# A change to a kernel

A Trainium2 kernel in raw Bass for eight cores. Each change is traced through the code before it is run; then its result is given, and at the end why.

## The inputs

The reference program's inputs, by name, type and shape, before any split over the cores:

~~~text
x: float32 [64, 64, 64, 32]
L0_conv_w1r: float32 [32, 32, 16, 16, 16]
L0_conv_w1i: float32 [32, 32, 16, 16, 16]
L0_conv_w2r: float32 [32, 32, 16, 16, 16]
L0_conv_w2i: float32 [32, 32, 16, 16, 16]
L0_conv_w3r: float32 [32, 32, 16, 16, 16]
L0_conv_w3i: float32 [32, 32, 16, 16, 16]
L0_conv_w4r: float32 [32, 32, 16, 16, 16]
L0_conv_w4i: float32 [32, 32, 16, 16, 16]
L1_conv_grid: float32 [12]
L1_conv_W: float32 [32, 8]
L2_conv_W: float32 [4, 3, 3, 32, 32]
L2_conv_b: float32 [4, 32]
L3_conv_W: float32 [32, 32, 32, 32]
~~~

## The kernel

This version passes the check below. Parts that the changes do not touch are left out, as marked.

~~~python
from contextlib import ExitStack
import concourse.bass as bass
from concourse import mybir
F32 = mybir.dt.float32
BF16 = mybir.dt.bfloat16
ALU = mybir.AluOpType
ACT = mybir.ActivationFunctionType
AX_X = mybir.AxisListType.X
D = H = W = 64
C = 32
G = 16
PAIR = 2
NP = D // PAIR
CORES = 8
OWN = D // CORES
OP = OWN // PAIR
PARTS = 2
PART_PAIRS = OP // PARTS
M = 16
KH = 2 * M
KHP = M + 1
KW = M
M3 = 32
KNOTS, BASES, ORDER = 12, 8, 3
# ... lines 25 to 35 left out
    def sb(self, name, shape, dt=F32):
        return self.ctx.enter_context(self.nc.sbuf_tensor(f"{self.tag}_{name}", shape, dt, side=self.side))
    def ps(self, name, cols=512):
        return self.ctx.enter_context(self.nc.psum_tensor(f"{self.tag}_{name}", [128, cols], F32))
    def sem(self, name):
        return self.ctx.enter_context(self.nc.semaphore(f"{self.tag}_{name}"))
# ... lines 42 to 97 left out
def row_variance_tensor(pe, st, i):
    pe.wait_ge(st.s_sq, i + 1)
    for d2 in range(PAIR):
        ins = pe.matmul(st.pv[:, d2 * 32:d2 * 32 + 32], st.var[:, d2, :],
# ... lines 102 to 110 left out
        self.avg_in = pl.sem("avg_in")
        self.minus_mean = [pl.sb(f"minus_mean{p}", [128, G]) for p in range(2)]
        self.dev = pl.sb("dev", [128, G, 2])
        self.dev2 = pl.sb("dev2", [128, G, 2])
        self.sq2 = pl.sb("sq2", [128, G, 2])
        self.ve = pl.sb("ve", [128, 2, G])
        self.turned = [pl.sb(f"turned{p}", [128, PAIR * G]) for p in range(2)]
        self.root = [pl.sb(f"root{p}", [128, PAIR]) for p in range(4)]
        self.rstd = pl.sb("rstd", [128, PAIR, 2 * G])
        self.mhalf = pl.sb("mhalf", [128, PAIR])
        self.avg = pl.sb("avg", [128, 128])
        self.pmv = pl.ps("pmv")[:, 0:2 * G]
        self.s_bn, self.s_ms, self.s_pmv = pl.sem("s_bn"), pl.sem("s_ms"), pl.sem("s_pmv")
        self.s_mean, self.s_dev, self.s_dev2 = pl.sem("s_mean"), pl.sem("s_dev"), pl.sem("s_dev2")
        self.s_sq2, self.s_sq = pl.sem("s_sq2"), pl.sem("s_sq")
        self.s_ve, self.s_turn, self.s_root = pl.sem("s_ve"), pl.sem("s_turn"), pl.sem("s_root")
        self.s_rstd, self.s_mh = pl.sem("s_rstd"), pl.sem("s_mh")
class Layer0:
    QUARTER = NP // 4
    RING, EARLY = 5, 4
    FIRST = RING + 2
    PIECES = 4
    ZBUFS = 4
    def __init__(self, nc, ctx, once, weights):
# ... lines 135 to 141 stand in the diff
        self.w_in = [pl.sem(f"w_in{p}") for p in range(self.FIRST)]
        self.fd, self.ed = pl.sb("fd", [128, 128]), pl.sb("ed", [128, 2, 128])
# ... lines 144 to 169 stand in the diff
        turn, slot = divmod(half - self.FIRST, self.RING)
        return slot, (half - self.FIRST if turn == 0 else half - self.RING), turn + 2
    def weights_of(self, half):
        slot = self.place(half)[0]
        return self.once[slot - self.RING] if slot >= self.RING else self.w_buf[slot]
    def load_weights(self, eng, half):
        eng.dma_start(self.weights_of(half)[:, :], self.weights[half]).then_inc(self.w_in[self.place(half)[0]], 16)
    def load_piece(self, eng, half, piece):
        eng.dma_start(self.weights_of(half)[piece::self.PIECES], self.weights[half][piece::self.PIECES]
                      ).then_inc(self.w_in[self.place(half)[0]], 16)
# ... lines 180 to 186 stand in the diff
        last, (once, turned) = l0.w_buf[l0.EARLY], l0.once
        X = [once[:, 0:ROW], once[:, ROW:2 * ROW], last[:, 0:ROW], last[:, ROW:2 * ROW], pl.sb("x4", [128, ROW])[:]]
# ... lines 189 to 195 stand in the diff
        P_z = [[pl.ps(f"pz{p}{half}") for half in range(2)] for p in range(2)]
        st = ForwardStats(pl)
        s_const = pl.sem("const")
        x_in = [pl.sem(f"x_in{p}") for p in range(BUFS)]
        z_out = l0.z_out
        s_xn = {"act": pl.sem("xn_act"), "pool": pl.sem("xn_pool")}
        s_h, s_rows, s_w, s_z = pl.sem("h"), pl.sem("rows"), pl.sem("w"), pl.sem("z")
        xv = x.rearrange("(n d) h w c -> n h d (w c)", d=PAIR)
        block = ctx.enter_context(nc.Block())
        STEPS = NP + 3
# ... lines 206 to 222 stand in the diff
                sp.dma_start(X[s % BUFS], xv[s]).then_inc(x_in[s % BUFS], 16)
            load(0)
            sp.dma_start(st.avg[:], consts["avg"]).then_inc(st.avg_in, 16)
            load(1)
            for dst, name in ((fh, "fh0"), (fw, "fw0")):
                sp.dma_start(dst[:], consts[name]).then_inc(s_const, 16)
            load(2)
            for s in range(STEPS):
                if s + 3 < NP:
                    if s + 3 >= BUFS:
                        for e in s_xn.values():
                            sp.wait_ge(e, s + 3 - BUFS + 1)
                    load(s + 3)
                if s == 4:
                    for dst, name in ((l0.fd, "fd0"), (l0.ed, "ed0"), (l0.diag, "diag8")):
                        sp.dma_start(dst[:], consts[name]).then_inc(l0.tables_in, 16)
                if NP - 2 <= s <= NP:
                    for e in s_xn.values():
                        sp.wait_ge(e, NP - 3)
                    for piece in ((0,), (1,), (2, 3))[s - NP + 2]:
                        l0.load_piece(sp, l0.EARLY, piece)
                if s == NP + 1:
                    for e in s_xn.values():
                        sp.wait_ge(e, NP)
                    l0.load_piece(sp, l0.RING, 0)
                if s >= 3:
# ... lines 249 to 267 stand in the diff
            def keep_rows(n, b):
                lo, hi = BANKS[b]
                act.wait_ge(s_h, len(BANKS) * n + b + 1)
                if b == 0 and n >= 2:
                    act.wait_ge(s_w, n - 1)
                act.activation(rows[n % 2][:, lo:hi].rearrange("p g r n -> p (g r n)"),
                               P_h[b][:, 0:(hi - lo) * 2 * PAIR * KHP], ACT.Copy).then_inc(s_rows, 1)
            for s in range(NP + 1):
                if s >= 1:
                    keep_rows(s - 1, 0)
                if s < NP:
                    act.wait_ge(st.s_mean, s + 1)
                    if s >= 2:
                        act.wait_ge(s_h, len(BANKS) * (s - 1))
                    for g in range(ON_ACT):
                        ins = act.activation(XN[s % 2][:, g * 128:g * 128 + 128].rearrange("p (c w) -> p c w", c=2),
                                             X[s % BUFS].rearrange("p (w g c) -> p g c w", g=G, c=2)[:, g],
                                             ACT.Identity, bias=st.minus_mean[s % 2][:, g:g + 1])
                    ins.then_inc(s_xn["act"], 1)
                if s >= 1:
                    keep_rows(s - 1, 1)
                    keep_rows(s - 1, 2)
            store(act, NP - 1, (1,))
        @block.gpsimd
        def _(pool):
# ... lines 293 to 296 left out
                pool.tensor_tensor(st.root[n % 4][:], st.turned[n % 2][:, 0:PAIR], st.mhalf[:], ALU.pow).then_inc(st.s_root, 1)
            pool.memset(st.mhalf[:], -0.5).then_inc(st.s_mh, 1)
            pool.wait_ge(st.s_mh, 1)
            for n in range(NP):
                pool.wait_ge(st.s_mean, n + 1)
                if n >= 2:
                    pool.wait_ge(s_h, len(BANKS) * (n - 1))
                pool.tensor_tensor(XN[n % 2][:, ON_ACT * 128:].rearrange("p (g c w) -> p g c w", c=2, w=W),
                                   X[n % BUFS].rearrange("p (w g c) -> p g c w", g=G, c=2)[:, ON_ACT:],
                                   st.minus_mean[n % 2][:, ON_ACT:].unsqueeze(2).unsqueeze(3)
                                   .broadcast_to([128, G - ON_ACT, 2, W]), ALU.add).then_inc(s_xn["pool"], 1)
                if n >= 1:
                    root(n - 1)
            root(NP - 1)
        @block.vector
        def _(dve):
            def spectra(m):
                p = m % ZBUFS
                dve.wait_ge(st.s_root, m + 1)
                if m >= 1:
                    dve.wait_ge(s_z, 2 * m)
                for d2 in range(PAIR):
                    dve.transpose(st.rstd[:, d2], st.root[m % 4][:, d2:d2 + 1].broadcast_to([128, 2 * G])
                                  ).then_inc(st.s_rstd, 1)
# ... lines 321 to 329 stand in the diff
            for s in range(STEPS):
                k, m = s - 1, s - 3
                if s < NP:
                    dve.wait_ge(x_in[s % BUFS], 16 * (s // BUFS + 1))
                    xg = X[s % BUFS].rearrange("p (w g c) -> p g w c", g=G, c=2)
                    for g in range(G):
                        ins = dve.bn_stats(st.bn[s % 2][:, g, :], xg[:, g])
                    ins.then_inc(st.s_bn, 1)
                    dve.wait_ge(st.s_bn, s + 1)
                    dve.tensor_tensor(st.sums[:, 0], st.bn[s % 2][:, :, 1], st.bn[s % 2][:, :, 4], ALU.add).then_inc(st.s_ms, 1)
                if m >= 0:
                    spectra(m)
                if s <= NP:
                    dve.wait_ge(st.s_pmv, s + 1)
                if s < NP:
                    dve.tensor_tensor(st.dev[:, :, :], st.bn[s % 2][:, :, 1::3], st.pmv[:, 0:G].unsqueeze(2).broadcast_to([128, G, 2]),
                                      ALU.subtract).then_inc(st.s_dev, 1)
                if 0 <= k < NP:
                    if k >= 1:
                        dve.wait_ge(st.s_turn, k)
                    dve.tensor_scalar(st.ve[:], st.pmv[:, G:2 * G].unsqueeze(1).broadcast_to([128, 2, G]), 1.0 / W, EPS,
                                      ALU.mult, ALU.add).then_inc(st.s_ve, 1)
                if s < NP:
# ... lines 353 to 355 left out
                if 0 <= k < NP:
# ... lines 357 to 360 left out
                if s < NP:
# ... lines 362 to 370 left out
        def _(pe):
            pe.wait_ge(st.avg_in, 16)
            def averages(s):
                lo, hi = (0 if s < NP else G), (2 * G if s >= 1 else G)
                if s < NP:
# ... lines 376 to 382 left out
                pe.matmul(st.pmv[:, lo:hi], st.avg[:, :], st.sums[:].rearrange("p a g -> p (a g)")[:, lo:hi],
                          start=True, stop=True).then_inc(st.s_pmv, 1)
            def over_h(n, b):
# ... lines 386 to 390 left out
                lo, hi = BANKS[b]
                width = 2 * PAIR * KHP
                for g in range(lo, hi):
                    ins = pe.matmul(P_h[b][:, (g - lo) * width:(g - lo + 1) * width], XN[n % 2][:, g * 128:g * 128 + 128],
                                    fh[:, :], start=True, stop=True)
                ins.then_inc(s_h, 1)
            def over_w(n):
                pe.wait_ge(s_rows, len(BANKS) * (n + 1))
                if n >= 2:
                    pe.wait_ge(s_z, 2 * (n - 1))
                for half in range(2):
                    for ri in range(2):
                        ins = pe.matmul(P_z[n % 2][half][:, 0:8 * PAIR * KHP], fw[:, ri, :],
                                        rows[n % 2][:, half * 8:half * 8 + 8, ri], start=(ri == 0), stop=(ri == 1))
                ins.then_inc(s_w, 1)
            for s in range(NP + 2):
                if s <= NP:
                    averages(s)
                if s == 1:
                    pe.wait_ge(s_const, 32)
                if 1 <= s <= NP:
                    over_h(s - 1, 0)
                if s >= 2:
                    over_w(s - 2)
# ... lines 415 to 425 stand in the diff
        R = [pl.sb(f"r{p}", [128, 4, 2, C]) for p in range(2)]
        Y = [(pl, Places(nc, ctx, "B", side="right"))[p].sb(f"y{p}", [128, 2, 4, 4, C]) for p in range(2)]
        P_d = pl.ps("pd", 2 * 512)
        P_m = [pl.ps(f"pm{p}", 2 * 512) for p in range(2)]
        P_y = [pl.ps(f"py{p}") for p in range(2)]
        s_zero = [pl.sem(f"zero{p}") for p in range(2)]
        s_turned, s_f, s_mm, s_cross = pl.sem("turned"), pl.sem("f"), pl.sem("mm"), pl.sem("cross")
        s_r, s_b, s_y = pl.sem("r"), pl.sem("b"), pl.sem("y")
# ... lines 434 to 440 stand in the diff
            eng.wait_ge(s_f, kw + 1)
            if kw < 2:
                eng.wait_ge(s_zero[kw], 1)
            else:
                eng.wait_ge(s_mm, 4 * (kw - 1))
            for k4 in (share, 2 + share):
                for rq in range(4):
                    role, q = divmod(rq, 2)
                    to = (2 * q + role) * 32
                    copy(SZ[kw % 2][to:to + 32, k4, :, :, q, :], banks[k4 * 32:k4 * 32 + 32, :, rq]
# ... lines 451 to 458 stand in the diff
            for u in range(l0.FIRST, HALVES):
                before = l0.place(u)[1]
                sp.wait_ge(s_mm, before + 1)
                l0.load_weights(sp, u)
                if u == l0.FIRST + 2 * l0.RING:
                    keep.spread_taps(sp)
                if before > l0.RING:
                    for dst, src, sem in others[0:4]:
                        sp.dma_start(dst, src).then_inc(sem, 16)
                    others = others[4:]
# ... lines 469 to 481 stand in the diff
        @block.scalar
        def _(act):
            def copy(dst, src):
                return act.activation(dst, src, ACT.Copy)
            def keep_rows(t):
                kw, hh = divmod(t, 2)
                g, p = kw // 4, kw // 4 % 2
                act.wait_ge(s_b, t + 1)
                if g >= 2 and t % 8 == 0:
                    act.wait_ge(y_out[p], 64)
                copy(Y[p][:, hh, :, kw % 4], P_y[t % 2][:, 0:128].rearrange("p (k o) -> p k o", k=4)).then_inc(s_y, 1)
                if t % 8 == 7:
                    act.wait_ge(s_y, t + 1)
# ... lines 495 to 502 stand in the diff
                    operands(act, copy, 0, t // 2 + 1)
                if t >= 1:
                    keep_rows(t - 1)
            keep_rows(TILES - 1)
            for p in range(2):
                act.wait_ge(y_out[p], 128)
        @block.vector
        def _(dve):
            def sums(t, half):
                u = 2 * t + half
                dve.wait_ge(s_mm, u + 1)
                if u >= 1:
                    dve.wait_ge(s_r, u)
                dve.tensor_tensor(cross[:], P_m[half][:, :].rearrange("p (n b) -> p n b", b=8),
                                  l0.diag[:].unsqueeze(1).broadcast_to([128, 128, 8]), ALU.mult).then_inc(s_cross, 1)
                dve.wait_ge(s_cross, u + 1)
                if t >= 2:
                    dve.wait_ge(s_b, t - 1)
# ... lines 521 to 529 stand in the diff
                sums(t, 0)
                if t % 2 == 0 and t // 2 + 1 < KW:
                    operands(dve, lambda d, s: dve.tensor_copy(d, s), 1, t // 2 + 1)
                sums(t, 1)
                keep.make(dve, t)
# ... lines 535 to 541 stand in the diff
                for kg in range(KH // 4):
                    ins = pe.matmul(P_d[:, kg * 128:kg * 128 + 128],
                                    T[:, 4 * kg:4 * kg + 4].rearrange("p h c -> p (h c)"), l0.fd[:, :],
                                    start=True, stop=True)
                ins.then_inc(s_f, 1)
            def products(t, half):
                u = 2 * t + half
                kw, hh = divmod(t, 2)
                if hh == 0:
                    for e in range(2):
                        pe.wait_ge(s_keep[e], 8 * kw + 4 * (half + 1))
                pe.wait_ge(*l0.loaded(u))
                if u >= 2:
                    pe.wait_ge(s_cross, u - 1)
                w = l0.weights_of(u)[:].rearrange("p (k g s f) -> p k g s f", k=2, g=4, s=2)
                for k2 in range(2):
                    for s in range(2):
                        at = k2 * 512 + s * 256
                        for kg in range(4):
                            ins = pe.matmul(P_m[half][kg * 32:kg * 32 + 32, at:at + 256],
                                            SZ[kw % 2][:, 2 * half + k2, hh * 4 + kg, 2 * s:2 * s + 2]
                                            .rearrange("p r q b -> p (r q b)"), w[:, k2, kg, s],
                                            start=True, stop=True, tile_position=(0, kg * 32))
                ins.then_inc(s_mm, 1)
# ... lines 566 to 574 left out
            for t in range(TILES):
                products(t, 0)
                if t % 2 == 0 and t // 2 + 1 < KW:
# ... lines 578 to 582 left out
class LayerConstants:
    KG = KNOTS // 4
    def __init__(self, nc, ctx, while_made, consts, params):
        pl, tmp = Places(nc, ctx, "K", side="right"), Places(nc, while_made, "M", side="right")
        KG = self.KG
        self.consts, self.params = consts, params
# ... lines 589 to 615 left out
    def loads(self):
# ... lines 617 to 623 left out
        for dst, name in ((self.gh, "gh0"), (self.gw, "gw0"), (self.fh, "fh3"), (self.fw, "fw3"), (self.ident, "ident"),
                          (self.gavg, "gavg"), (self.gsum, "gsum"), (self.avg, "avg"), (self.var, "var"), (self.dc, "dc3")):
            jobs.append((dst[:], self.consts[name], self.s_const))
# ... lines 627 to 656 left out
    def conv_taps(self, dve):
# ... lines 658 to 662 left out
        for g in range(4):
            rows = slice(g * C, g * C + C)
            for dw in range(3):
                ins = dve.tensor_copy(self.WC[rows, :, g + 2 - dw, :], taps[rows, :, dw, :])
# ... lines 667 to 669 left out
    def conv_middle(self, dve):
        taps, rows = self.wsum[:].rearrange("q (a b o) -> q a b o", a=3, b=3), slice(3 * C, 4 * C)
# ... lines 672 to 676 left out
        places = self.BR[rows, :].rearrange("q (w c) -> q w c", c=C)
        for n, (lo, hi) in enumerate(((0, 1), (1, 17), (17, 18))):
            self.link(dve, dve.tensor_scalar(places[:, lo:hi], self.whole[rows, n].unsqueeze(1).broadcast_to([C, hi - lo, C]),
                                             -0.5, None, ALU.mult))
    def conv_bias(self, dve):
        for part in range(3):
            left_over = self.BT if part == 0 else self.rest
            self.link(dve, dve.tensor_copy(self.piece[:], left_over[:]))
            rows = slice(part * C, part * C + 1)
            self.link(dve, dve.tensor_copy(self.BR[rows, :].rearrange("q (w c) -> q w c", c=C),
                                 self.piece[rows, :].unsqueeze(1).broadcast_to([1, 18, C])))
            self.link(dve, dve.tensor_tensor(self.rest[:], left_over[:], self.piece[:], ALU.subtract))
    def knot_products(self, dve):
# ... lines 690 to 692 left out
        def gap(a, b):
            lo = KNOTS * a + b
            return flat[:, lo:lo + (KNOTS + 1) * (BASES - 1) + 1:KNOTS + 1]
# ... lines 696 to 715 left out
    def spline_weights(self, dve):
        mid = self.gk[:, MID:MID + 1]
        for k in range(4):
            rows, knots = slice(k * C, k * C + C), slice(k * self.KG, (k + 1) * self.KG)
            self.link(dve, dve.tensor_scalar(self.rel[rows], self.gk[rows, knots], mid[rows], None, ALU.subtract))
            self.link(dve, dve.tensor_scalar(self.far[rows], self.rel[rows], -1.0 if k < 2 else 1.0, None, ALU.mult))
            for g in range(self.KG):
                knot = k * self.KG + g
                self.link(dve, dve.tensor_scalar(self.CB[rows, g], self.ident[rows, rows], self.coef[rows, knot:knot + 1],
                                                 1.0 if k < 2 else -1.0, ALU.mult, ALU.mult))
                self.link(dve, dve.tensor_scalar(self.CA[rows, g], self.ident[rows, rows], self.coef[rows, knot:knot + 1],
                                                 self.far[rows, g:g + 1], ALU.mult, ALU.mult))
# ... lines 728 to 730 left out
def phase_images(nc, x, keep, conv3_w, images_dram, spectra3_dram, mixed_dram, out):
    with ExitStack() as ctx:
        pl = Places(nc, ctx, "C")
        KG = keep.KG
        gh, gw, fh, fw, ident, gavg, gsum = keep.gh, keep.gw, keep.fh, keep.fw, keep.ident, keep.gavg, keep.gsum
        SG, WC, BR, ones, CA, CB = keep.SG, keep.WC, keep.BR, keep.ones, keep.CA, keep.CB
        low, high, shut, dc = keep.low, keep.high, keep.shut, keep.dc
        mid, f0, slope0 = keep.gk[:, MID:MID + 1], keep.f0, keep.slope0
# ... lines 739 to 747 left out
        hw = pl.sb("rows", [128, 4 * 512])
        Z = [pl.sb(f"z{p}", [128, G, PAIR * M3]) for p in range(2)]
# ... lines 750 to 753 left out
        st = RowStats(pl, P_s, keep.avg, keep.var)
# ... lines 755 to 772 left out
        z_out = [pl.sem(f"z_out{p}") for p in range(2)]
# ... lines 774 to 781 left out
        first_in, first_pool = [[pl.sem(f"{name}{b}") for b in range(4)] for name in ("first_in", "first_pool")]
# ... lines 783 to 791 left out
        TURNS, GROUPS = M3 // 4, M3 // 8
# ... lines 793 to 812 left out
        def first(i):
            return i == 0
        def last(i):
# ... lines 816 to 820 left out
        for i in range(OP):
            if not end(i):
                TAKEN.append(("back0", i + 2, 2))
            if not first(i):
# ... lines 825 to 827 left out
            if last(i):
                TAKEN.append(("mix3", 0, 2))
            if not first(i):
                TAKEN.append(("spectra3", i - 1, 2))
        TAKEN += [("mix3", 2, 2), ("rows3", OP - 1, 4), ("spectra3", OP - 1, 2)]
        TURN_OF = {(what, i): sum(t[2] for t in TAKEN[:at]) for at, (what, i, _) in enumerate(TAKEN)}
# ... lines 834 to 856 left out
        def copied(eng, i, b):
            if i == 0:
                eng.wait_ge(first_in[b], 16 * (11 if b == 0 else ON_SP))
# ... lines 860 to 863 left out
        def copies(eng, i, lo, hi, at, cols, sem):
            for k, w4 in [divmod(n, 4) for n in range(lo, hi)]:
                eng.dma_start(TT[k * C:k * C + C, w4, at:at + cols], XT[i % 3][w4 * C:w4 * C + C, at:at + cols]
                              ).then_inc(sem, 16)
        def store_z(eng, i, p, channels):
# ... lines 869 to 871 left out
            for c2 in channels:
                for ri in range(2):
                    lo = c2 * 64 + ri * 32
                    at = i % PART_PAIRS * PAIR * M3
                    eng.dma_start(spectra3_dram[i // PART_PAIRS, :, :, c2, ri, at:at + PAIR * M3],
                                  Z[p][lo:lo + 32]).then_inc(z_out[p], 16)
        def load_spectra3(eng, e, u, turns, bands):
            for p in range(2):
                eng.wait_ge(z_out[p], 64 * (e + 1))
# ... lines 881 to 883 left out
        def store_mixed(eng, e, rows):
# ... lines 885 to 890 left out
            for j in rows:
                eng.dma_start(dst3[e, j], GS[e][j * 32:j * 32 + 32].rearrange("q s t o -> q s (t o)")
                              ).then_inc(mixed_out[e], 16)
        def load_mixed(eng, i, images):
            eng.wait_ge(mixed_out[i // PART_PAIRS], 16 * 4)
            at = i % PART_PAIRS * PAIR
            for d2 in images:
                for ri in range(2):
                    eng.dma_start(IM3[i][d2 * 64 + ri * 32:d2 * 64 + ri * 32 + 32].rearrange("p (k n) -> p k n", k=4),
                                  mixed_dram[i // PART_PAIRS, :, :, ri, at + d2]).then_inc(im3_in[i], 16)
        @block.sync
        def _(sp):
            def load(i):
                if later(i):
                    sp.wait_ge(ring, bank_of("turn", i - 2, 3)[2])
                for d2 in range(PAIR):
                    sp.dma_start(IM[i % 2][d2 * 64:d2 * 64 + 64], images_dram[i * PAIR + d2].rearrange("r k f -> (r k) f")
# ... lines 908 to 921 left out
            for b in range(4):
                copies(sp, 0, 0, 6 if b == 0 else ON_SP, b * 512, 512, first_in[b])
# ... lines 924 to 933 left out
            for d2 in range(PAIR):
                sp.wait_ge(s_y, 4 * OP)
                sp.dma_start(gh[d2 * 64:d2 * 64 + 64], keep.consts["gh3"]).then_inc(table3_in, 16)
            sp.dma_start(gw3[:], keep.consts["gw3"]).then_inc(table3_in, 16)
# ... lines 938 to 960 left out
        def _(pool):
            pool.memset(st.mhalf[:, :, :], -0.5).then_inc(st.s_mh, 1)
            pool.wait_ge(st.s_mh, 1)
            def channel_root(i):
                pool.wait_ge(s_ve1, i + 1)
                if not first(i):
# ... lines 967 to 986 left out
            for i in range(OP):
                if not last(i):
# ... lines 989 to 993 left out
                if not first(i):
# ... lines 995 to 997 left out
        def _(act):
            def rows_back(i):
                for l in range(2):
                    k, before, use = bank_of("back0", i, l)
                    act.wait_ge(ring, use)
                    if l == 0 and not first(i):
# ... lines 1004 to 1014 left out
            def rows3(i, parts):
                for l in parts:
                    k, before, use = bank_of("rows3", i, l)
                    act.wait_ge(ring, use)
                    if l == 0 and not first(i):
# ... lines 1020 to 1026 left out
            def square(i, n):
                if n >= 4 or not first(i):
# ... lines 1029 to 1044 left out
            def rows3_back(i):
                for b2 in range(2):
# ... lines 1047 to 1049 left out
                    for d2 in range(PAIR):
                        act.activation(AI3[i % 2][:, 8 * b2:8 * b2 + 8].rearrange("q g (h d) -> q (g h) d", d=PAIR)
                                       [:, :, d2], H3[b2][d2][:, :], ACT.Copy).then_inc(s_ai3, 1)
# ... lines 1053 to 1056 left out
            copies(act, 0, 6, 11, 0, 512, first_in[0])
            turned(1, (0, 1, 2, 3))
            for i in range(OP):
                for n in range(TILES):
# ... lines 1061 to 1063 left out
                    if n in (5, 6, 7) and not first(i):
                        after_conv(i - 1, {5: (0,), 6: (1, 2), 7: (3,)}[n])
                    if n in (9, 10) and not first(i):
# ... lines 1067 to 1069 left out
                    if n == 11 and last(i):
# ... lines 1071 to 1086 left out
        def _(dve):
# ... lines 1088 to 1096 left out
            def normalise(i):
# ... lines 1098 to 1101 left out
                for d2 in range(PAIR):
                    for half in range(2):
                        ins = dve.bn_stats(bn1[:, d2, half * 6:half * 6 + 6], xi[:, d2, half * 8:half * 8 + 8])
# ... lines 1105 to 1125 left out
            def scale_in(i):
# ... lines 1127 to 1135 left out
                for d2 in range(PAIR):
                    dve.tensor_scalar(xi[:, d2], xi[:, d2], middle[:, d2:d2 + 1], rstd1[:, d2:d2 + 1],
                                      ALU.subtract, ALU.mult).then_inc(s_tn, 1)
            def spectra(i):
                p = i % 2
                if later(i):
                    dve.wait_ge(z_out[p], 64 * (i // 2))
# ... lines 1143 to 1146 left out
                for l in range(2):
                    k, before, use = bank_of("spectra3", i, l)
                    dve.wait_ge(ring, use)
                    dve.tensor_tensor(Z[p][:, l * 8:l * 8 + 8].rearrange("q g (d h) -> q g d h", d=PAIR),
# ... lines 1151 to 1153 left out
            def clamp(i, n):
# ... lines 1155 to 1157 left out
                if n >= 3 or not first(i):
# ... lines 1159 to 1161 left out
            def add_spline(i, b):
# ... lines 1163 to 1169 left out
                for d2 in range(PAIR):
                    dve.scalar_tensor_tensor(ub[:, d2], ui[:, d2], slope[p][:, d2:d2 + 1], xi[:, d2], ALU.add,
                                             ALU.mult).then_inc(s_ub, 1)
                dve.wait_ge(s_sum, TILES * i + KG * b + KG)
                for d2 in range(PAIR):
                    dve.wait_ge(s_ub, 8 * i + 2 * b + d2 + 1)
                    dve.scalar_tensor_tensor(xi[:, d2], fi[:, d2], level[p][:, d2:d2 + 1], ub[:, d2], ALU.add, ALU.add,
                                             accum_out=sum2[:, b, d2:d2 + 1]).then_inc(s_x2, 1)
            def signs(i):
# ... lines 1179 to 1181 left out
                if not first(i):
# ... lines 1183 to 1198 left out
            for i in range(OP):
                if not first(i):
                    add_spline(i - 1, 3)
                if not last(i):
                    normalise(i + 1)
                if not first(i):
                    signs(i - 1)
                if not last(i):
# ... lines 1207 to 1210 left out
                if not last(i):
# ... lines 1212 to 1214 left out
                if not last(i):
# ... lines 1216 to 1219 left out
                if not first(i):
# ... lines 1221 to 1227 left out
                if not first(i):
# ... lines 1229 to 1232 left out
                if not first(i):
                    row_stats_end(dve, st, i - 1, (i - 1) % 2)
                if not last(i):
                    for n in range(3):
                        clamp(i + 1, n)
                if not first(i):
                    spectra(i - 1)
# ... lines 1240 to 1244 left out
            spectra(OP - 1)
# ... lines 1246 to 1256 left out
        def _(pe):
            def back0(i):
# ... lines 1259 to 1263 left out
                for g in range(8):
                    for ri in range(2):
                        for d2 in range(PAIR):
                            rows = slice(d2 * 64, d2 * 64 + 64)
                            ins = pe.matmul(PB[d2][ri * 64:ri * 64 + 64, g * 64:g * 64 + 64], IM[i % 2][rows, g::8],
                                            gh[rows, ri * 64:ri * 64 + 64], start=True, stop=True,
                                            tile_position=(d2 * 64, ri * 64))
                            if g == 7 and ri == 1:
# ... lines 1272 to 1283 left out
            def turn(i, blocks):
                if blocks[0] == 0:
                    pe.wait_ge(s_x1, 4 * i + 4)
                for b in blocks:
# ... lines 1288 to 1290 left out
                    for n in range(4):
                        at = (4 * b + n) * 128
                        ins = pe.transpose(PB[k][:, n * 128:n * 128 + 128], X[i % 2][:, at:at + 128], ident[:, :])
                    ins.then_inc(ring, 1)
            def mean1_tensor(i):
                pe.wait_ge(s_ms1, i + 1)
                if not first(i):
# ... lines 1298 to 1302 left out
            def conv(i, b):
                if b == 0:
                    pe.wait_ge(s_sg, i + 1)
                lo, bank = b * 512, block_bank("x3", i, b)
                for blk in range(max(4 * b - 1, 0), min(4 * b + 5, 16)):
                    c0 = max((4 * blk - 1) * C, lo)
                    c1 = min((4 * blk + 5) * C, lo + 512)
                    off = (4 * blk - 1) * C
                    for dh in range(3):
                        pe.matmul(bank[:, c0 - lo:c1 - lo], SG[:, blk, PAIR * dh:PAIR * dh + 128],
# ... lines 1313 to 1317 left out
            def forward3(i, parts):
                if parts[0] == 0:
                    pe.wait_ge(s_x3, 4 * i + 4)
                for l in parts:
                    k, before, use = bank_of("rows3", i, l)
                    pe.wait_ge(free[k], before)
                    for n in range(8):
                        at = (8 * l + n) * W
                        for ri in range(2):
                            ins = pe.matmul(PB[k][ri * 64:ri * 64 + 64, n * 64:n * 64 + 64], X3[i][:, at:at + W],
                                            fh[:, ri * 64:ri * 64 + 64], start=True, stop=True, tile_position=(0, ri * 64))
                    ins.then_inc(ring, 1)
            def forward3_w(i, l):
# ... lines 1331 to 1340 left out
                for d2 in range(PAIR):
                    ins = pe.matmul(PB[k][:, d2 * M3:512:PAIR * M3], dc[:, d2], st.ms[:, l * 8:l * 8 + 8],
                                    start=False, stop=True, skip_group_check=True)
                ins.then_inc(ring, 1)
            def turn_back(i, b):
                pe.wait_ge(s_x2, 8 * i + 2 * b + 2)
                block_free(pe, "x3", i, b)
                for n in range(4):
                    at = (4 * b + n) * 128
                    ins = pe.matmul(block_bank("x3", i, b)[:, n * 128:n * 128 + 128], XT[i % 3][:, at:at + 128], ident[:, :],
                                    start=(n == 0), stop=False, is_transpose=True, skip_group_check=True)
                ins.then_inc(s_t, 1)
            def add_up(i, n):
                b, g = n // KG, n % KG
                squared(pe, i, n)
                if g == 0 and (n > 0 or not first(i)):
# ... lines 1357 to 1362 left out
                if g == 0 and (n > 0 or not first(i)):
# ... lines 1364 to 1371 left out
            def mix3(e, u):
# ... lines 1373 to 1381 left out
                for t in range(2):
                    for h in range(M3):
                        at, row = (t * TURNS + h // 4) * C, h % 4 * 32
                        ins = pe.matmul(bank[row:row + 32, at:at + C],
                                        XD[:, 2 * u + t].rearrange("q k n h -> q (k n) h")[:, :, h], WD[2 * u + t][:, h],
                                        start=True, stop=True, tile_position=(0, row))
                ins.then_inc(s_mix if e else ring, 1)
            def over_h3(i, b2):
# ... lines 1390 to 1400 left out
                for g in range(8):
                    for ri in range(2):
                        for d2 in range(PAIR):
                            rows, part = slice(d2 * 64, d2 * 64 + 64), slice(ri * 64, ri * 64 + 64)
                            ins = pe.matmul(H3[b2][d2][part, g * 64:g * 64 + 64], IM3[i][rows, 8 * b2 + g::16],
                                            gh[rows, part], start=True, stop=True, tile_position=(d2 * 64, ri * 64))
                            if g == 7 and ri == 1:
# ... lines 1408 to 1429 left out
            for i in range(OP):
                for n in range(TILES):
                    add_up(i, n)
                    if n == 0 and not first(i):
# ... lines 1434 to 1436 left out
                    if n == 1 and not last(i):
                        mean1_tensor(i + 1)
                    if n == 1 and not first(i):
                        turn_back(i - 1, 1)
                        turn_back(i - 1, 2)
                    if n == 2 and not last(i):
                        variance1_tensor(i + 1)
                    if n == 2 and not first(i):
                        conv(i - 1, 0)
                    if n == 3 and not first(i):
                        conv(i - 1, 1)
                        conv(i - 1, 2)
                    if n == 4 and not first(i):
# ... lines 1450 to 1453 left out
                    if n in (6, 7) and not first(i):
                        forward3(i - 1, {6: (0, 1), 7: (2, 3)}[n])
                    if n == 8 and not first(i):
# ... lines 1457 to 1459 left out
                    if n in (8, 9) and last(i):
                        mix3(0, n - 8)
                    if n == 9 and not first(i):
                        row_variance_tensor(pe, st, i - 1)
                    if n == 10 and not first(i):
# ... lines 1465 to 1503 left out
def tables():
    import numpy as np
    kd = np.r_[0:M, -M:0]
    n = np.arange(D)
    full = 2 * D - 1
# ... lines 1509 to 1516 left out
    ch, sh = cis(np.arange(KHP), n, full)
    ck, sk = cis(np.r_[0:M, -1:-M - 1:-1], n, full)
    c, s = cis(kd, n, full)
    back = inverse_rows(c, s).reshape(2, 2, 2, M // 2, 2, D)
    depth_back = np.zeros((4, 2, 2, M // 2, 2, 4, 4, D))
    for kg in range(4):
        depth_back[kg, :, :, :, :, kg, :2] = back.transpose(0, 2, 3, 1, 4, 5)
    depth_back = depth_back.reshape(128, 2, 4, 2, 2, D).transpose(0, 1, 2, 3, 5, 4)
    out = {"fh0": forward_rows(ch, sh, sc), "gh0": np.tile(inverse_rows(ck, sk), (2, 1)), "ed0": depth_back}
    fre = np.concatenate([c.T, s.T])
    fim = np.concatenate([-s.T, c.T])
    roles = np.stack([np.stack([fre, fim], -1), np.stack([-fim, fre], -1)], 1)
    depth = roles.reshape(128, 2, 2, 2, 8, 2).transpose(0, 1, 3, 2, 5, 4).reshape(128, 128)
    quarter, at, part = np.meshgrid(np.arange(4), np.arange(D // 4), np.arange(2), indexing="ij")
    out["fd0"] = np.zeros((128, 128))
    out["fd0"][4 * (D // 4 * part + at) + quarter] = depth[part * D + quarter * (D // 4) + at]
    cw, sw = cis(np.arange(KW), n, full)
# ... lines 1534 to 1536 left out
    weight = np.where(np.arange(KW) == 0, 1.0, 2.0)[:, None] * sc
    out["gw0"] = np.concatenate([np.einsum("kw,oq->kowq", weight * t, np.eye(4)).reshape(64, 256) for t in (cw, -sw)])
    k3 = np.arange(M3)
    c3, s3 = cis(k3, n, H)
    out["fh3"] = forward_rows(c3, s3)
    out["gh3"] = inverse_rows(c3, s3)
    out["fw3"] = np.stack([np.stack([c3, -s3]), np.stack([s3, c3])]).transpose(0, 3, 1, 2).reshape(128, 64)
    weight = np.where(k3 == 0, 1.0, 2.0)[:, None] / (H * W)
    order = k3.reshape(M3 // 4, 4).T.reshape(-1)
    out["gw3"] = np.concatenate([np.einsum("kw,oq->kowq", (weight * t)[order], two).reshape(64, 128) for t in (c3, -s3)])
    image = np.kron(np.ones((64, 64)), np.eye(2))
    out["avg"] = image / 128
    out["var"] = np.stack([np.repeat((np.arange(128) % 2 == d)[:, None], 128, 1) / (H * W * 2.0)
                           for d in range(2)], 1)
    group = (np.arange(128) % 32) // 2
    same = (group[:, None] == group[None, :]).astype(float)
    out["gavg"] = same / 32
    out["gsum"] = same / (H * W * 2.0)
    out["ident"] = np.eye(128)
    out["dc3"] = np.zeros((128, PAIR, 128))
    for d in range(PAIR):
        out["dc3"][d::PAIR, d, 0::64] = -H * W / 128
    out["diag8"] = (np.arange(128)[:, None] % 8 == np.arange(8)[None, :]).astype(float)
    return {k: np.ascontiguousarray(v, dtype=np.float32) for k, v in out.items()}
# ... lines 1561 to 1567 stand in the diff
    params = (args["L1_conv_grid"], args["L1_conv_W"], args["L2_conv_W"], args["L2_conv_b"])
    with ExitStack() as kept:
# ... lines 1570 to 1578 stand in the diff
    import numpy as np
    tiles = np.empty((KW, 2, 2, 2, 2, 2, 2, G // 2, 2, 4, 2, C, M // 2), np.float32)
    for n in range(4):
        dh, hh = divmod(n, 2)
        for role, part in enumerate("ri"):
            w = np.asarray(inputs[f"L0_conv_w{n + 1}{part}"])
            if hh == 1:
                w = w[:, :, :, ::-1]
            w = w.reshape(2, G // 2, 2, C, 2, M // 2, 4, 2, 2, KW)
            tiles[:, hh, :, :, role, :, :, :, :, :, dh] = w.transpose(9, 7, 4, 0, 2, 1, 8, 6, 3, 5)
    return tiles.reshape(4 * KW, 128, 4096)
def kernel(**inputs):
    import numpy as np
    import concourse.bacc as bacc
    from concourse.bass_utils import run_bass_kernel_spmd
    nc = bacc.Bacc("TRN2", target_bir_lowering=False, num_devices=1)
    arrays, args, consts = {}, {}, {}
    def shared(key, name, array):
        arrays[name] = array
        return nc.dram_tensor(name, array.shape, F32, kind="ExternalInput").ap()
    for key in _WHOLE:
        args[key] = shared(key, f"in_{key}", np.ascontiguousarray(inputs[key]))
    args["L0_conv_w"] = shared("L0_conv_w", "in_L0_conv_w", weight_tiles(inputs))
    args["L3_conv_W"] = shared("L3_conv_W", "in_L3_conv_W", np.ascontiguousarray(
        np.asarray(inputs["L3_conv_W"]).reshape(M3, M3 // 4, 4, C, C).transpose(1, 2, 3, 0, 4).reshape(M3 // 4, 128, M3 * C)))
    args["x_own"] = nc.dram_tensor("in_x_own", (OWN, H, W, C), F32, kind="ExternalInput").ap()
    tabs = tables()
    inverse_depth = tabs.pop("ed0")
    for name, table in tabs.items():
        consts[name] = shared(name, f"table_{name}", table)
    consts["ed0"] = nc.dram_tensor("table_ed0", (128, 2, 128), F32, kind="ExternalInput").ap()
    out = nc.dram_tensor("out_y", (OWN, H, W, C), F32, kind="ExternalOutput").ap()
    build(nc, args, consts, out)
    in_maps = []
    for core in range(CORES):
# ... lines 1614 to 1618 left out
~~~

## The check

Each version is built for the chip and then run in the instruction-level simulator with its race detector on. The run must end, and the outputs must be finite and agree with the reference within bounds. A version can fail by a data race, a semaphore race, a deadlock, NaN or inf, wrong values, a read of memory that it has not written, or a refusal by the build. The simulator fills memory that was never written with NaN and refuses most reads of bytes that still belong to an earlier tile. The race detector takes semaphore waits and drains, with what follows from them, as order. Queue order serves between TensorE's matmuls and transposes, except in the row-tile case below; on another engine it does not order a compute instruction's write after an earlier compute instruction's read, whatever the distance. It also counts as data races, when nothing orders them, two engines on one PSUM bank and 32-partition quadrant, reads included; two matmuls from different row tiles of one tiling mode into one bank and quadrant; and two Pool instructions in which different Q7 cores both read or both write the same 16 partitions, the cores being counted from each operand's start partition. A wait on an engine's compute instruction covers its earlier compute instructions. Most reads of SBUF or PSUM bytes last written under another tensor's name are refused, padding included.

## Change 1, to the kernel above

~~~diff
--- before.py
+++ after.py
@@ -135,7 +135,6 @@
         pl = Places(nc, ctx, "L0")
         self.weights = weights
         self.modes = pl.sb("modes", [128, KW * 1024])
-        self.modes_in, self.first_in, self.rest_in = pl.sem("modes_in"), pl.sem("first_in"), pl.sem("rest_in")
         self.w_buf = [pl.sb(f"w{p}", [128, 4096]) for p in range(self.RING)]
         right = Places(nc, once, "L0", side="right")
         self.once = [right.sb(f"once{p}", [128, 4096]) for p in range(self.FIRST - self.RING)]
@@ -144,26 +143,12 @@
         self.diag = pl.sb("diag", [128, 8])
         self.tables_in = pl.sem("tables_in")
         self.z_out = [pl.sem(f"z_out{p}") for p in range(self.ZBUFS)]
-        self.read = 0
-    def read_back(self, eng, spectra_dram, lo, hi, cut=0, cuts=1):
+    def row_of(self, image, ri):
+        quarter, at = divmod(image, D // 4)
+        return 4 * (ri * D // 4 + at) + quarter
+    def all_in(self, eng, pairs):
         for p in range(self.ZBUFS):
-            eng.wait_ge(self.z_out[p], 64 * ((hi + self.ZBUFS - 1 - p) // self.ZBUFS))
-        quarter, width = lo // self.QUARTER, KW * 1024 // cuts
-        rows = PAIR * (hi - lo)
-        at, many = 0, 2 * rows
-        eng.dma_start(self.modes[4 * at + quarter:4 * (at + many - 1) + quarter + 1:4, cut * width:(cut + 1) * width],
-                      spectra_dram[quarter].rearrange("r d h k f -> (r d) (h k f)")
-                      [at:at + many, cut * width:(cut + 1) * width]).then_inc(self.modes_in, 16)
-        self.read += 1
-    def read_few(self, eng, spectra_dram, lo, hi, ri, first, last, sem):
-        for p in range(self.ZBUFS):
-            eng.wait_ge(self.z_out[p], 64 * ((hi + self.ZBUFS - 1 - p) // self.ZBUFS))
-        quarter, many = lo // self.QUARTER, PAIR * (hi - lo)
-        at = ri * D // 4 + PAIR * (lo % self.QUARTER)
-        start = 4 * at + quarter
-        dst = self.modes[start:start + 4 * (many - 1) + 1:4, :].rearrange("p (a f) -> p a f", a=4)
-        src = spectra_dram[quarter].rearrange("r d h k f -> (r d) (h k f)")[at:at + many].rearrange("p (a f) -> p a f", a=4)
-        eng.dma_start(dst[:, :, first * 256:last * 256], src[:, :, first * 256:last * 256]).then_inc(sem, 16)
+            eng.wait_ge(self.z_out[p], 128 * ((pairs + self.ZBUFS - 1 - p) // self.ZBUFS))
     def place(self, half):
         if half < self.FIRST:
             return half, None, 1
@@ -180,7 +165,7 @@
     def loaded(self, half):
         slot, _, times = self.place(half)
         return self.w_in[slot], 16 * (self.PIECES + times - 1)
-def phase_forward(nc, x, consts, spectra_dram, l0):
+def phase_forward(nc, x, consts, l0):
     with ExitStack() as ctx:
         pl = Places(nc, ctx, "A")
         BUFS = 5
@@ -189,7 +174,7 @@
         XN = [turned[:, p * ROW:(p + 1) * ROW] for p in range(2)]
         rows = [pl.sb(f"rows{p}", [128, G, 2, PAIR * KHP]) for p in range(2)]
         ZBUFS = l0.ZBUFS
-        Z = [pl.sb(f"z{p}", [128, PAIR, 2, KHP, G // 2]) for p in range(ZBUFS)]
+        Z = [pl.sb(f"z{p}", [128, PAIR, KHP, 2, G // 2]) for p in range(ZBUFS)]
         fh = pl.sb("fh", [128, 2 * PAIR * KHP])
         fw = pl.sb("fw", [128, 2, 128])
         P_h = [pl.ps(f"ph{b}") for b in range(3)]
@@ -206,17 +191,18 @@
         BANKS = [(0, 6), (6, 11), (11, 16)]
         ON_ACT = 8
         PIECE_AT = {2 + 7 * i // 4: divmod(i, l0.PIECES) for i in range(l0.EARLY * l0.PIECES)}
-        READ_AT = {hi + 4 + cut: (hi - l0.QUARTER, hi, cut) for hi in (8, 16, 24) for cut in range(4)}
         def store(eng, n, signs):
-            p, (quarter, at) = n % ZBUFS, divmod(n, l0.QUARTER)
+            p = n % ZBUFS
             eng.wait_ge(s_z, 2 * (n + 1))
             for sign in signs:
                 for ri in range(2):
                     lo = sign * 64 + ri * 32
-                    dst = spectra_dram[quarter, ri, at * PAIR:(at + 1) * PAIR, :, :, sign * 128:sign * 128 + 128]
-                    eng.dma_start(dst.rearrange("d a k f -> k (d a) f"),
-                                  Z[p][lo:lo + 32, :, :, sign:sign + M].rearrange("k d a h g -> k (d a) (h g)")
-                                  ).then_inc(z_out[p], 16)
+                    for d2 in range(PAIR):
+                        row = l0.row_of(n * PAIR + d2, ri)
+                        dst = l0.modes[row:row + 1, :].rearrange("o (k f) -> o k f", k=32)
+                        eng.dma_start(dst[:, :, sign * 256:sign * 256 + 256],
+                                      Z[p][lo:lo + 32, d2, sign:sign + M].rearrange("k h a g -> k (h a g)")
+                                      ).then_inc(z_out[p], 16)
         @block.sync
         def _(sp):
             def load(s):
@@ -249,19 +235,7 @@
                     store(sp, s - 3, (0, 1) if s - 3 < NP - 1 else (0,))
                 if s in PIECE_AT:
                     l0.load_piece(sp, *PIECE_AT[s])
-                if s in READ_AT:
-                    lo, hi, cut = READ_AT[s]
-                    l0.read_back(sp, spectra_dram, lo, hi, cut, 4)
-                if s == NP:
-                    for ri in range(2):
-                        for k in (0, KW // 2):
-                            l0.read_few(sp, spectra_dram, NP - 8, NP - 4, ri, k, k + KW // 2, l0.modes_in)
-                            l0.read += 1
                 if s == NP + 1:
-                    for ri in range(2):
-                        for k in (0, KW // 2):
-                            l0.read_few(sp, spectra_dram, NP - 4, NP - 2, ri, k, k + KW // 2, l0.modes_in)
-                            l0.read += 1
                     l0.load_piece(sp, l0.RING, 1)
         @block.scalar
         def _(act):
@@ -321,9 +295,9 @@
                 dve.wait_ge(st.s_rstd, PAIR * (m + 1))
                 dve.wait_ge(s_w, m + 1)
                 if m >= ZBUFS:
-                    dve.wait_ge(z_out[p], 64 * (m // ZBUFS))
+                    dve.wait_ge(z_out[p], 128 * (m // ZBUFS))
                 for half in range(2):
-                    dve.tensor_tensor(Z[p][:, :, half].rearrange("p d h g -> p g d h"),
+                    dve.tensor_tensor(Z[p][:, :, :, half].rearrange("p d h g -> p g d h"),
                                       P_z[m % 2][half][:, 0:8 * PAIR * KHP].rearrange("p (g d h) -> p g d h", g=8, d=PAIR),
                                       st.rstd[:, :, half * 8:half * 8 + 8].rearrange("p d g -> p g d").unsqueeze(3)
                                       .broadcast_to([128, 8, PAIR, KHP]), ALU.mult).then_inc(s_z, 1)
@@ -415,11 +389,10 @@
                 if 1 <= s <= NP:
                     over_h(s - 1, 1)
                     over_h(s - 1, 2)
-def phase_depth(nc, l0, keep, spectra_dram, images_dram):
+def phase_depth(nc, l0, keep, images_dram):
     with ExitStack() as ctx:
         pl = Places(nc, ctx, "B")
         TILES, HALVES = 2 * KW, 4 * KW
-        READS = l0.read
         T = pl.sb("t", [128, KH, C])
         SZ = [pl.sb(f"sz{p}", [128, 4, 8, 4, 2, 8]) for p in range(2)]
         cross = pl.sb("cross", [128, 128, 8])
@@ -434,7 +407,8 @@
         s_keep = [pl.sem(f"keep{e}") for e in range(2)]
         y_out = [pl.sem(f"y_out{p}") for p in range(2)]
         block = ctx.enter_context(nc.Block())
-        spectra = l0.modes[:].rearrange("p (a k h g) -> p k a h g", k=KW, a=4, g=8)
+        spectra = l0.modes[:].rearrange("p (c k h a g) -> p k c h a g", c=2, k=KW, a=2, g=8)
+        spread = T[:].rearrange("p h (a c g) -> p c h a g", a=2, c=2)
         banks = P_d[:].rearrange("p (kh rq n m) -> p kh rq n m", kh=8, rq=4, m=8)
         dst = images_dram.rearrange("d r (h g k) (w f) -> w g (d r) h k f", h=2, g=4, w=KW // 4)
         def operands(eng, copy, share, kw):
@@ -451,8 +425,6 @@
                          ).then_inc(s_keep[share], 1)
         @block.sync
         def _(sp):
-            l0.read_few(sp, spectra_dram, NP - 2, NP, 0, 0, 2, l0.first_in)
-            l0.read_few(sp, spectra_dram, NP - 2, NP, 0, 2, KW, l0.rest_in)
             for half, piece in ((l0.RING, 2), (l0.RING, 3), *((l0.RING + 1, n) for n in range(l0.PIECES))):
                 l0.load_piece(sp, half, piece)
             others = keep.loads()
@@ -469,13 +441,11 @@
         @block.gpsimd
         def _(pool):
             pool.memset(SZ[1][:], 0.0).then_inc(s_zero[1], 1)
-            pool.wait_ge(l0.modes_in, 16 * READS)
-            pool.wait_ge(l0.first_in, 32)
+            l0.all_in(pool, NP)
             for kw in range(1, KW):
-                if kw == 2:
-                    pool.wait_ge(l0.rest_in, 32)
                 pool.wait_ge(s_f, kw)
-                pool.tensor_copy(T[:].rearrange("p h (a g) -> p a h g", a=4), spectra[:, kw]).then_inc(s_turned, 1)
+                for c in range(2):
+                    pool.tensor_copy(spread[:, c], spectra[:, kw, c]).then_inc(s_turned, 1)
                 if kw == 4:
                     pool.wait_ge(s_mm, l0.FIRST)
                     keep.clear(pool)
@@ -495,8 +465,6 @@
                     for kg in range(4):
                         act.dma_start(dst[g, kg], Y[p][kg * 32:kg * 32 + 2 * OWN].rearrange("p h k w o -> p h k (w o)")
                                       ).then_inc(y_out[p], 16)
-            l0.read_few(act, spectra_dram, NP - 2, NP, 1, 0, 2, l0.first_in)
-            l0.read_few(act, spectra_dram, NP - 2, NP, 1, 2, KW, l0.rest_in)
             operands(act, copy, 0, 0)
             for t in range(TILES):
                 if t % 2 == 0 and t // 2 + 1 < KW:
@@ -521,9 +489,9 @@
                 dve.tensor_reduce(R[t % 2][:, 2 * half:2 * half + 2].rearrange("p k s o -> p (k s o)"), cross[:],
                                   AX_X, ALU.add).then_inc(s_r, 1)
             dve.memset(SZ[0][:], 0.0).then_inc(s_zero[0], 1)
-            dve.wait_ge(l0.modes_in, 16 * READS)
-            dve.wait_ge(l0.first_in, 32)
-            dve.tensor_copy(T[:].rearrange("p h (a g) -> p a h g", a=4), spectra[:, 0]).then_inc(s_turned, 1)
+            l0.all_in(dve, NP)
+            for c in range(2):
+                dve.tensor_copy(spread[:, c], spectra[:, 0, c]).then_inc(s_turned, 1)
             dve.wait_ge(l0.tables_in, 48)
             operands(dve, lambda d, s: dve.tensor_copy(d, s), 1, 0)
             for t in range(TILES):
@@ -535,7 +503,7 @@
         @block.tensor
         def _(pe):
             def transform(kw):
-                pe.wait_ge(s_turned, kw + 1)
+                pe.wait_ge(s_turned, 2 * kw + 2)
                 if kw >= 1:
                     for e in range(2):
                         pe.wait_ge(s_keep[e], 8 * kw)
@@ -1561,7 +1529,6 @@
 def build(nc, args, consts, out):
     def scratch(name, shape):
         return nc.dram_tensor(name, shape, F32).ap()
-    spectra = scratch("spectra", [4, 2, D // 4, 2, 32, 256])
     images = scratch("images", [OWN, 2, KH, KW * C])
     spectra3 = scratch("spectra3", [PARTS, M3, G, 2, 2, PART_PAIRS * PAIR * M3])
     mixed = scratch("mixed", [PARTS, M3, 4, 2, PART_PAIRS * PAIR, M3 // 4 * C])
@@ -1570,9 +1537,9 @@
         with ExitStack() as ctx:
             with ExitStack() as once:
                 l0 = Layer0(nc, ctx, once, args["L0_conv_w"])
-                phase_forward(nc, args["x"], consts, spectra, l0)
+                phase_forward(nc, args["x"], consts, l0)
             keep = LayerConstants(nc, kept, ctx, consts, params)
-            phase_depth(nc, l0, keep, spectra, images)
+            phase_depth(nc, l0, keep, images)
         phase_images(nc, args["x_own"], keep, args["L3_conv_W"], images, spectra3, mixed, out)
 _WHOLE = ["x", "L1_conv_grid", "L1_conv_W", "L2_conv_W", "L2_conv_b"]
 def weight_tiles(inputs):
~~~

### Trace

1. The diff, hunk by hunk.
 - Layer0: semaphores `modes_in`, `first_in`, `rest_in` and the counter `read` go. `read_back` and `read_few` go. `row_of` and `all_in` come.
 - `phase_forward` loses `spectra_dram`. Z becomes `[128, PAIR, KHP, 2, G // 2]`.
 - `store` writes SBUF `l0.modes` directly, one DMA per sign, ri and d2. `READ_AT` goes.
 - SP loop: `read_back`, and the `read_few` calls at s == NP and s == NP + 1, go.
 - `spectra`: the z_out wait becomes 128 per turn, and Z is indexed with half in fourth place.
 - `phase_depth`: new views `spectra` and `spread`; the SP and ACT `read_few` calls go.
 - Pool and DVE: `all_in` replaces the old waits, and two copies per kw increment `s_turned`. PE waits for `2 * kw + 2`.
 - `build`: the DRAM scratch `spectra` goes.

2. Do the new stores fill `modes`? `row_of(image, ri)` gives 4*(16*ri + at) + quarter. Image 0, ri 0 gives row 0; image 31, ri 1 has quarter 1, at 15, row 125; image 63, ri 1 gives 127. The 64 x 2 pairs map one to one onto 128 rows. Each row has 16384 elements, viewed as 32 x 512; sign 0 fills 0:256 and sign 1 fills 256:512 of each. The source is 32 partitions with 16*2*8 = 256 contiguous elements. Both sides count 8192 elements in the order k, f. The passing `X[s % BUFS]` load also pairs a [128, 2048] side with a [64, 2, 2048] side, so equal counts in differently grouped dims can build. Both SBUF sides take partitions from dim 0. Every byte of `modes` is written under its own name.

3. Does the depth phase read this layout correctly? An element lies at k32*512 + sign*256 + h*16 + a*8 + g. The view `(c k h a g)` with c=2, k=16, h=32 (2 signs x 16), a=2, g=8 has strides 8192, 512, 16, 8, 1, which agrees with k32 = 16c + k. The old T channel was (a4 g) with a4 = 2*half + c; `spread` uses `(a c g)`, the same place. `spread[:, c]` and `spectra[:, kw, c]` are both [128, 32, 2, 8]. The values reach T unchanged.

4. The z_out counts. A pair makes 2 signs x 2 ri x 2 d2 = 8 DMAs, 128 increments. `spectra(4)` waits 128 on z_out[0], which is store 0 alone; store 4 is issued only after `s_z` reaches 10. For m = 31 the wait is 128*7, made by stores 3, 7, ..., 27. `all_in(32)` asks 128*8 on each: (32+3-0)//4 = 8 and (32+3-3)//4 = 8. Store 31 is split, 64 from SP and 64 from ACT, and the full total covers both. These counts agree.

5. `s_turned`. DVE's copies for kw 0 give 2 and PE waits 2. Pool at kw 1 waits `s_f` 1, hence transform(0), then makes 4; PE waits 4. At kw 15 Pool waits 15 and makes 32, as PE requires. The two copies write disjoint columns of T and use the same Q7 partition split. T is overwritten only after the transform that read it has completed. No increment arrives out of turn.

6. The removed blocks carried waits. Old SP at s == NP + 1 = 33 ran `read_few(..., NP - 4, NP - 2, ...)`, waiting for z_out with hi = 30: p=0 asks 33//4 = 8, p=1 32//4 = 8, p=2 31//4 = 7, p=3 30//4 = 7. So stores 28 and 29, the last readers of Z[0] and Z[1], had completed before SP left phase A. Does anything in the new version still wait for them? SP at s=33 waits `s_xn`, stores 30 and loads two pieces; at s=34 it stores 31. `store` waits only `s_z`. DVE's last z_out[0] wait is at m=28, for 128*7, which is store 24. For z_out[1] it is m=29, store 25. ACT only issues its half of store 31. Nothing in phase A awaits stores 28 to 31.

7. Which phase B bytes lie on Z? Both phases allocate on the left from the same base, since Layer0's left tensors persist and `keep` is on the right. Phase A per partition: x4 is 2048*4 = 8192, bytes 0 to 8192. The two `rows` are 16*2*2*17*4 = 4352 each, to 16896. Each Z is 2*17*2*8*4 = 2176: Z[0] 16896 to 19072, Z[1] to 21248, Z[2] to 23424, Z[3] to 25600. Phase B: T 4096, SZ[0] 4096 to 12288, SZ[1] 12288 to 20480, cross to 24576, R to 26624. SZ[1] therefore covers all of Z[0] and part of Z[1].

8. The first writer there is Pool: `pool.memset(SZ[1][:], 0.0).then_inc(s_zero[1], 1)`, followed only afterwards by `l0.all_in(pool, NP)`. The eight DMAs of store 28 read Z[0] and those of store 29 read Z[1]. The block boundary can align the engines, but a DMA outlives its issuer. The Trainium skill, on DMA bandwidth and descriptors, makes the completion semaphore the ordering a kernel author has. Phase B itself ends with explicit `act.wait_ge(y_out[p], 128)`, so the code does not lean on the block's end for DMAs. The old arrangement matches: 28 and 29 were awaited before the memset, while Z[2] and Z[3] lie under cross and R, written after DVE's waits.

9. The remaining overlaps. DVE's memset of SZ[0], 4096 to 12288, lies over x4 and rows[0], whose stored readers are engines and not Z DMAs. Cross and R are written after `all_in(dve, NP)`, so stores 30 and 31 are closed. T lies at 0 to 4096, clear of Z. Only the SZ[1] memset precedes its wait.

10. Weighing. Layout, row map, semaphore totals and operands hold. The removed SP waits were also what protected Z[0] and Z[1] from the early Pool memset, and `all_in` stands after that memset. The missing order exists on every schedule, so the race detector should report a DMA read of Z against Pool's write of SZ[1]. The residual doubt is whether the end of the block counts as waiting for DMAs. The forecast is a data race at the start of the depth phase.

Verdict before the run: it fails with a data race (chance of passing: 8 in 100).

### Result

The version failed with a data race.

~~~text
RaceCondition: Single-core race (core 0)
WRITE(B_sz1) without proper synchronization with prior op READ(A_z0) that updates L0_z_out0 to 912, but this WRITE only waited on L0_z_out0 >= 896. The prior op is SDMA packets on HWDGE queue of SP (qSPDynamicHW) engines 0,1,2,3,4,5,6,7,8,9,10,11,12,13,14,15 (#280 on engine 0).
Prior Instruction I-419 :  SP DMACopy wait:S[A_z]>=58 out=[dt.float32@L0_modes_set+573440:[[16384, 1], [512, 32], [1, 256]]] in=[dt.float32@A_z0_set:[[544, 32], [1, 1], [1, 256]]] queue=qSPDynamicHW mode=Copy oob_is_err=True cce_op=AluOpType.bypass single_packet=False ant_dge_precooked=False  update:S[L0_z_out0]+=16
Current Instruction I-3811 :  PL Memset out=[dt.float32@B_sz1_set:[[2048, 128], [1, 2048]]] mode=Const constant=0  update:S[B_zero1]++1
~~~

## Trying a fix

Step 8 found this fault. The prior DMA, I-419, is store 28's first: its output offset 573440 is row 35 of `modes`, and it takes `L0_z_out0` from 896 to 912. Memset I-3811 holds only 896. A repair must put Pool's `all_in` before that memset.

~~~diff
--- before.py
+++ after.py
@@ -441,6 +441,6 @@
         @block.gpsimd
         def _(pool):
+            l0.all_in(pool, NP)
             pool.memset(SZ[1][:], 0.0).then_inc(s_zero[1], 1)
-            l0.all_in(pool, NP)
             for kw in range(1, KW):
                 pool.wait_ge(s_f, kw)
~~~

With `all_in` first, the memset has seen 1024 on all four `z_out` semaphores, so every store has finished reading Z. No deadlock follows: all stores are issued in phase A and need nothing from Pool's memset, and `s_zero[1]` still rises once. DVE's early memset covers only x4 and rows[0]; cross and R come after its own `all_in`. What remains is a hidden fault in the layout or in a left-out line. Chance of passing: 88 in 100.

The patched version passed the check.

The run confirms that the wait ahead of the memset closes the race, and the detector reported no other; the patched version was not run on a chip. The patch cures the fault. "A repair must put Pool's `all_in` before that memset" is too strong: any wait for stores 28 and 29 that reaches the memset would do. The memset now also waits for stores 30 and 31, whose buffers lie clear of SZ[1], so that overlap is given up.

## Why change 1 failed

A DMA still reads its source after its issuer has moved on, so an engine instruction may overwrite the source of a DMA issued from SP only behind a wait that covers that DMA's completion. In the passing kernel SP's `read_few(sp, spectra_dram, NP - 4, NP - 2, ...)` gave that wait before phase A ended.

A chip could be harmed: the Trainium skill's page on DMA bandwidth and descriptors gives the completion semaphore as the available order, so the memset may put zeros into data still bound for `modes`. Not run on a chip.

The trace in hindsight. The forecast was right. The deciding steps 6, 7 and 8 hold. The result settles the doubt in step 10: the end of the block did not stand for completion of the DMAs. The operands judged legal in step 2 were built. Store 29 against SZ[1] (Z[1], bytes 19072 to 21248) is a likely second pair that the message does not name; the wait in the patched version covers it too.

To carry over. When a change removes waits, alone or along with the DMAs that they stood before, list which earlier DMAs they covered. Then compare the bytes of those DMAs with every later write that no other wait orders after them, including memsets placed ahead of the next phase's waits.
